# Attention block: a third normalised-row buffer and a separate landing semaphore for the final tile's store, spread and turn

A Trainium2 kernel in raw Bass, reviewed for correctness before it was run.

## The reference

~~~python
import numpy as np
import jax
import jax.numpy as jnp
def _softmax(x, axis=-1):
    return jax.nn.softmax(x, axis=axis)
def _gelu(x):
    return jax.nn.gelu(x, approximate=True)
def _silu(x):
    return jax.nn.silu(x)
def _sigmoid(x):
    return jax.nn.sigmoid(x)
def _layernorm(x, axis=-1, eps=1e-05):
    m = jnp.mean(x, axis=axis, keepdims=True)
    v = jnp.var(x, axis=axis, keepdims=True)
    return (x - m) / jnp.sqrt(v + eps)
def _scatter_add(tgt, idx, src, axis=0):
    return tgt.at[idx].add(src)
def _segment_sum(src, seg, n):
    return jax.ops.segment_sum(src, seg, n)
kernel_name = 'mk_pixart_resid_d1_seqx_r4_71a25c'
def setup_inputs(seed: int=0):
    np.random.seed(seed)
    _w = jnp.asarray
    def _rec_inputs():
        import jax
        import jax.numpy as jnp
        _rk = jax.random.key(seed)
        x = -0.0002928 + 1 * jax.random.normal(jax.random.fold_in(_rk, 1), (4, 512, 512), jnp.float32)
        _lenS = 512 - jax.random.randint(jax.random.fold_in(_rk, 7), (4,), 0, max(1, 512 // 4) + 1, jnp.int32)
        _lenS2 = 512 - jax.random.randint(jax.random.fold_in(_rk, 8), (4,), 0, max(1, 512 // 4) + 1, jnp.int32)
        _ctx_2048P = jax.random.normal(jax.random.fold_in(_rk, 11), (4, 16, 512), jnp.float32)
        _ctx_2048c = jax.random.dirichlet(jax.random.fold_in(_rk, 511), 0.3 * jnp.ones((16,), jnp.float32), (4, 512))
        _ctx_2048t = jnp.einsum('bsk,bkd->bsd', _ctx_2048c, _ctx_2048P)
        _ctx_2048t = _ctx_2048t * jax.lax.rsqrt(jnp.mean(jnp.square(_ctx_2048t)) + 1e-12) * 0.953939
        ctx_2048 = -1.39393e-06 + 0.999914 * (_ctx_2048t + 0.3 * jax.random.normal(jax.random.fold_in(_rk, 611), (4, 512, 512), jnp.float32))
        itok_B_779_1933 = jax.random.randint(jax.random.fold_in(_rk, 12), (4,), 779, 1934, jnp.int32)
        return (x, ctx_2048, itok_B_779_1933)
    x, ctx_2048, itok_B_779_1933 = _rec_inputs()
    def _L0_xcond_setup():
        import jax, jax.numpy as jnp
        import numpy as np
        NUM_HEADS = 8
        HEAD_DIM = 64
        AVG_K_LENGTH = 20
        SCALE = 1.0 / (HEAD_DIM ** 0.5 * float(np.log(AVG_K_LENGTH)))
        key = jax.random.key(seed)
        k1, k2, k3, k4 = jax.random.split(key, 4)
        B, HD, LQ, LK = (4, NUM_HEADS * HEAD_DIM, 512, 512)
        q = jax.random.normal(k1, (B, HD, LQ), dtype=jnp.float32)
        k = jax.random.normal(k2, (B, HD, LK), dtype=jnp.float32)
        v = jax.random.normal(k3, (B, HD, LK), dtype=jnp.float32)
        k_length = jax.random.randint(k4, (B,), 128, LK + 1, dtype=jnp.int32)
        return {'q': q, 'k': k, 'v': v, 'k_length': k_length}
    _L0_xcond_all = _L0_xcond_setup()
    _L0_xcond_in = {k: v for k, v in _L0_xcond_all.items() if k in ()}
    del _L0_xcond_all
    def _L0_ffn_setup():
        import jax, jax.numpy as jnp
        import numpy as np
        B, S, D = (2, 512, 512)
        E, H, TOP_K = (8, 352, 2)
        SH = 352
        ROUTED_SCALE = 2.5
        key = jax.random.key(seed)
        ks = jax.random.split(key, 8)
        std = 0.02
        return {'x': jax.random.normal(ks[0], (B, S, D), jnp.float32), 'gate_w': jax.random.normal(ks[1], (E, D), jnp.float32) * std, 'w1': jax.random.normal(ks[2], (E, D, H), jnp.float32) * std, 'w3': jax.random.normal(ks[3], (E, D, H), jnp.float32) * std, 'w2': jax.random.normal(ks[4], (E, H, D), jnp.float32) * std, 'sw1': jax.random.normal(ks[5], (D, SH), jnp.float32) * std, 'sw3': jax.random.normal(ks[6], (D, SH), jnp.float32) * std, 'sw2': jax.random.normal(ks[7], (SH, D), jnp.float32) * std}
    _L0_ffn_all = _L0_ffn_setup()
    _L0_ffn_in = {k: v for k, v in _L0_ffn_all.items() if k in ('gate_w', 'w1', 'w2', 'w3', 'sw1', 'sw2', 'sw3')}
    del _L0_ffn_all
    return {'x': x, 'ctx_2048': ctx_2048, 'itok_B_779_1933': itok_B_779_1933, 'L0_ffn_gate_w': _L0_ffn_in['gate_w'], 'L0_ffn_w1': _L0_ffn_in['w1'], 'L0_ffn_w2': _L0_ffn_in['w2'], 'L0_ffn_w3': _L0_ffn_in['w3'], 'L0_ffn_sw1': _L0_ffn_in['sw1'], 'L0_ffn_sw2': _L0_ffn_in['sw2'], 'L0_ffn_sw3': _L0_ffn_in['sw3']}
def reference(x, ctx_2048, itok_B_779_1933, L0_ffn_gate_w, L0_ffn_w1, L0_ffn_w2, L0_ffn_w3, L0_ffn_sw1, L0_ffn_sw2, L0_ffn_sw3):
    import jax
    import jax.numpy as jnp
    def _L0_xcond_ref(q, k, v, k_length):
        import jax, jax.numpy as jnp
        import numpy as np
        NUM_HEADS = 8
        HEAD_DIM = 64
        AVG_K_LENGTH = 20
        SCALE = 1.0 / (HEAD_DIM ** 0.5 * float(np.log(AVG_K_LENGTH)))
        b, hd, lq = q.shape
        lk = k.shape[-1]
        d = hd // NUM_HEADS
        qh = q.reshape(b, NUM_HEADS, d, lq)
        kh = k.reshape(b, NUM_HEADS, d, lk)
        vh = v.reshape(b, NUM_HEADS, d, lk)
        s = SCALE * jnp.log(k_length.astype(jnp.float32))[:, None, None, None]
        attn = jnp.einsum('bhdq,bhdk->bhqk', qh, kh)
        attn = jax.nn.softmax(s * attn, axis=-1)
        out = jnp.einsum('bhqk,bhdk->bhdq', attn, vh)
        return out.reshape(b, hd, lq)
    def _L0_ffn_ref(x, gate_w, w1, w2, w3, sw1, sw2, sw3):
        import jax, jax.numpy as jnp
        import numpy as np
        B, S, D = (2, 512, 512)
        E, H, TOP_K = (8, 352, 2)
        SH = 352
        ROUTED_SCALE = 2.5
        b, s, d = x.shape
        xt = x.reshape(b * s, d)
        scores = jax.nn.sigmoid(xt @ gate_w.T)
        top_scores, top_idx = jax.lax.top_k(scores, TOP_K)
        top_scores = top_scores / (jnp.sum(top_scores, axis=-1, keepdims=True) + 1e-20)
        top_scores = top_scores * ROUTED_SCALE
        combine = jnp.sum(jax.nn.one_hot(top_idx, E, dtype=xt.dtype) * top_scores[..., None], axis=1)
        h = jnp.einsum('td,edh->eth', xt, w1)
        u = jnp.einsum('td,edh->eth', xt, w3)
        y = jnp.einsum('eth,ehd->etd', jax.nn.silu(h) * u, w2)
        routed = jnp.einsum('etd,te->td', y, combine)
        shared = jax.nn.silu(xt @ sw1) * (xt @ sw3) @ sw2
        return (routed + shared).reshape(b, s, d)
    x = x + _L0_xcond_ref(_layernorm(x, axis=-1), ctx_2048, ctx_2048, itok_B_779_1933)
    x = x + _L0_ffn_ref(_layernorm(x, axis=-1), L0_ffn_gate_w, L0_ffn_w1, L0_ffn_w2, L0_ffn_w3, L0_ffn_sw1, L0_ffn_sw2, L0_ffn_sw3)
    return x
_drawn_inputs = setup_inputs
def setup_inputs(seed=0):
    import zlib
    import numpy as np
    out = dict(_drawn_inputs(seed))
    spreads = {}
    factors = {}
    for name, (base, spread) in spreads.items():
        noise = np.random.default_rng([zlib.crc32(name.encode()), seed]).standard_normal(out[name].shape)
        drawn = base * np.exp(spread * noise) if base else spread * noise
        out[name] = jnp.asarray(drawn.astype(out[name].dtype))
    for name, factor in factors.items():
        out[name] = (out[name] * factor).astype(out[name].dtype)
    return out
~~~

## The kernel before

This version passed the check below.

Parts that the change does not touch are left out, as marked.

~~~python
from contextlib import ExitStack
import numpy as np
import concourse.bass as bass
from concourse import mybir
ALU = mybir.AluOpType
ACT = mybir.ActivationFunctionType
AX = mybir.AxisListType
F32 = mybir.dt.float32
F32R = mybir.dt.float32r
BF16 = mybir.dt.bfloat16
I32 = mybir.dt.int32
U32 = mybir.dt.uint32
P = 128
EPS = 1e-5
HEADS = 8
DH = 64
SCALE = 1.0 / (DH ** 0.5 * float(np.log(20)))
def spread_blocks(sp, blocks, rows, landed):
    for a in range(4):
        sp.dma_start(blocks[a * 32:(a + 1) * 32], rows[:, bass.ts(a, P)]).then_inc(landed, 16)
def turn_blocks(nc, turned, blocks):
    return nc.vector.transpose(turned.rearrange("p c (i q) -> p q c i", q=4),
                               blocks.rearrange("p q (i c) -> p q c i", c=turned.shape[1]))
def part_sum(part):
    return 32 if part == 2 else 16
def load_part(sp, weights, part, w, landed):
    f = weights["f"][part]
# ... lines 28 to 31 left out
    H = w.shape[0]
# ... lines 33 to 50 left out
def attention_block(nc, ctx, dims, dram, keep):
    B, C, L = dims["B"], dims["C"], dims["L"]
    NH = B * HEADS
    NT = B * C // P
    KC = L // P
    def sb(name, shape, dt=F32):
        return ctx.enter_context(nc.sbuf_tensor(name, shape, dt))
    def sem(name):
        return ctx.enter_context(nc.semaphore(name))
    x1, xt = keep["x1"], keep["xt"]
    ident, ones_f = keep["ident"], keep["ones_f"]
    gate_t, logits_t, weights = keep["gate_t"], keep["logits_t"], keep["weights"]
    E, H = dims["E"], dims["H"]
    xd = [sb(f"xd{p}", [P, L]) for p in range(2)]
    kd = [sb(f"kd{p}", [P, L]) for p in range(2)]
    k_rows = [sb(f"k_rows{p}", [P, 4, P]) for p in range(2)]
    q_f = sb("q_f", [DH, L])
    q_hi = [sb(f"q_hi{p}", [P, L], F32R) for p in range(2)]
    q_lo = [sb(f"q_lo{p}", [P, L], F32R) for p in range(2)]
    k_hl = [sb(f"k_hl{p}", [P, L], F32R) for p in range(2)]
    k_h1 = [sb(f"k_h1{p}", [P, L], F32R) for p in range(2)]
    v_t = [sb(f"v_t{p}", [P, KC, 3, DH]) for p in range(2)]
    probs = [sb(f"probs{p}", [P, KC, L]) for p in range(2)]
    diag = sb("diag", [P, KC, P], F32R)
    numer = sb("numer", [P, L])
    sums_t = sb("sums_t", [P, L])
    recip_col = sb("recip_col", [P, L // 32])
    recip = sb("recip", [P, L])
    attn = sb("attn", [P, L])
    x_hat = [sb(f"x_hat{p}", [P, L]) for p in range(2)]
    x_blocks = [sb(f"x_blocks{p}", [P, 4, P]) for p in range(2)]
    x_turned = sb("x_turned", [P, KC, P])
    gate_sb = sb("gate_sb", [E, L])
    neg_ident = sb("neg_ident", [P, P])
    ones_r = sb("ones_r", [P, P], F32R)
    zeros_f = sb("zeros_f", [P, L])
    stats = [sb(f"stats{p}", [P, 6]) for p in range(2)]
    mv = [sb(f"mv{p}", [P, 2]) for p in range(2)]
    rstd = [sb(f"rstd{p}", [P, 2]) for p in range(2)]
    var_e = sb("var_e", [P, 1])
    minus_half = sb("minus_half", [P, 1])
    stats2 = sb("stats2", [P, 6])
    mv2 = sb("mv2", [P, 2])
    rstd2 = sb("rstd2", [P, 2])
    qmax = [sb(f"qmax{p}", [P, KC]) for p in range(2)]
    len_i = sb("len_i", [P, B], I32)
    len_f = sb("len_f", [P, B])
    len_ln = sb("len_ln", [P, B])
    s_pair = sb("s_pair", [P, NH // 2])
    ps_max = ctx.enter_context(nc.psum_tensor("ps_max", [P, 2, L], F32))
    ps_s = ctx.enter_context(nc.psum_tensor("ps_s", [P, KC, L], F32))
    ps_o = [ctx.enter_context(nc.psum_tensor(f"ps_o{p}", [P, L], F32)) for p in range(2)]
# ... lines 103 to 123 left out
    klo_made = sem("klo_made")
    max_ready = sem("max_ready")
    max_taken = sem("max_taken")
    diag_made = sem("diag_made")
    row_ready = sem("row_ready")
    row_made = sem("row_made")
    v_made = sem("v_made")
    s_ready = sem("s_ready")
    exp_done = sem("exp_done")
    pv_done = sem("pv_done")
    numer_made = sem("numer_made")
    sums_turned = sem("sums_turned")
    recip_made = sem("recip_made")
    attn_made = sem("attn_made")
    x1_made = sem("x1_made")
    stats2_raw = sem("stats2_raw")
    stats2_made = sem("stats2_made")
    rstd2_made = sem("rstd2_made")
    xhat_made = sem("xhat_made")
    xhat_stored = sem("xhat_stored")
    blocks_landed = sem("blocks_landed")
    blocks_turned = sem("blocks_turned")
    xt_made = sem("xt_made")
    gate_landed = sem("gate_landed")
    gate_turned = sem("gate_turned")
    gate_made = sem("gate_made")
    logits_ready = sem("logits_ready")
    logits_made = sem("logits_made")
    w_landed = [sem(f"shared_w{n}_landed") for n in (1, 3, 2)]
    whi_made = sem("shared_whi_made")
    wlo_made = sem("shared_wlo_made")
    pool_passed, act_passed, dve_passed, sp_passed = (sem(f"{e}_passed") for e in ("pool", "act", "dve", "sp"))
    x_rows = dram["x"].rearrange("b (h d) l -> (b h) d l", d=DH)
    c_rows = dram["ctx"].rearrange("b (h d) l -> (b h) d l", d=DH)
    xn_rows = dram["xn"]
    k_pairs = dram["ctx"].rearrange("b (i g j) (a f) -> (b i) a j g f", g=4, j=32, a=4)
    head_rows = [slice(0, DH), slice(DH, P)]
    def within(i, p, ahead=0):
        return not isinstance(i, int) or 0 <= 2 * i + p + ahead < NH
    block = ctx.enter_context(nc.Block("attention"))
    @block.sync
    def _(sp):
        def load(i, b):
            for p in range(2):
                if not isinstance(i, int) or i >= 1:
                    heads = 2 * i + (p - 1)
                    if not isinstance(i, int):
                        heads = sp.snap(heads)
                    sp.wait_ge(klo_made, heads)
                    sp.wait_ge(qlo_made, heads)
                    sp.wait_ge(kh1_made, heads)
                    sp.sem_inc(sp_passed, 1)
                for half in head_rows:
                    sp.dma_start(xd[p][half, :], x_rows[2 * i + p]).then_inc(x_landed[p], 16)
                for half in head_rows:
                    sp.dma_start(kd[p][half, :], c_rows[2 * i + p]).then_inc(k_landed[p], 16)
            if not isinstance(i, int) or i >= 2:
                pairs = i - 1 if isinstance(i, int) else sp.snap(i - 1)
                sp.wait_ge(v_made, pairs)
                sp.sem_inc(sp_passed, 1)
            for a in range(4):
                sp.dma_start(k_rows[b][a * 32:(a + 1) * 32, :, :], k_pairs[i, a]).then_inc(rows_landed[b], 16)
        def store(t, b):
            made, turned = t + 1, t - 1
            if not isinstance(t, int):
                made, turned = sp.snap(made), sp.snap(turned)
            sp.wait_ge(xhat_made, made)
            if not isinstance(t, int):
                sp.sem_inc(sp_passed, 1)
            if not isinstance(t, int) or t >= 2:
                sp.wait_ge(blocks_turned, turned)
            if not isinstance(t, int):
                sp.sem_inc(sp_passed, 1)
            spread_blocks(sp, x_blocks[b], x_hat[b], blocks_landed)
            sp.dma_start(xn_rows[bass.ts(t, P), :], x_hat[b][:, :]).then_inc(xhat_stored, 16)
        def load_x1(tiles):
            rows = dram["x"].rearrange("b (t p) l -> p (b t) l", p=P)
            sp.dma_start(x1[:, tiles, :], rows[:, tiles]).then_inc(x1_landed, 16)
        load(0, 0)
        sp.dma_start(len_i[:, :], dram["lengths"].partition_broadcast(P)).then_inc(len_landed, 16)
        sp.dma_start(gate_sb[:, :], dram["gate"]).then_inc(gate_landed, 16)
        load_x1(slice(0, NT // 2))
        load(1, 1)
        sp.wait_ge(consts_made, 1)
        sp.dma_start(xn_rows[NT * P:NT * P + P, :], zeros_f[:, :]).then_inc(pad_stored, 16)
        sp.dma_start(dram["out"][NT * P:NT * P + P, :], zeros_f[:, :]).then_inc(pad_stored, 16)
        load(2, 0)
        load_x1(slice(NT // 2, NT))
        load(3, 1)
        for i in range(4, 6):
            load(i, i % 2)
            store(i - 4, i % 2)
        with sp.Fori(1, (NT - 4) // 2) as k:
            for b in range(2):
                load(k * 2 + (4 + b), b)
                store(k * 2 + b, b)
        for n, w in enumerate((dram["sw1"], dram["sw3"], dram["sw2"])):
            load_part(sp, weights, n, w, w_landed[n])
        for t in range(NT - 4, NT):
            store(t, t % 2)
        sp.wait_ge(xhat_stored, 16 * NT)
        sp.wait_ge(pad_stored, 32)
    @block.gpsimd
    def _(pool):
        nc.gpsimd.memset(ident[:, :], 0.0).then_inc(ident_zero, 1)
        pool.wait_ge(ident_zero, 1)
        nc.gpsimd.affine_select(out=ident[:, :], in_=ident[:, :], compare_op=ALU.not_equal, fill=1.0, base=0,
                                pattern=[[-1, P]], channel_multiplier=1).then_inc(ident_made, 1)
        nc.gpsimd.memset(minus_half[:, :], -0.5).then_inc(ident_zero, 1)
        pool.wait_ge(ident_zero, 2)
        def inverse_sigma(made, count, mean_var, out):
            nc.gpsimd.tensor_scalar(var_e[:, :], mean_var[:, 1:2], EPS, None, ALU.add).then_inc(rstd_step, 1)
            pool.wait_ge(rstd_step, count * 2 + 1)
            nc.gpsimd.tensor_tensor(out[:, 0:1], var_e[:, :], minus_half[:, :], ALU.pow).then_inc(rstd_step, 1)
            pool.wait_ge(rstd_step, count * 2 + 2)
            pool.sem_inc(pool_passed, 1)
            nc.gpsimd.tensor_scalar(out[:, 1:2], mean_var[:, 0:1], out[:, 0:1], -1.0, ALU.mult,
                                    ALU.mult).then_inc(made, 1)
        def queries(i, p, calls):
            pool.wait_ge(stats_made, 2 * i + p + 1)
            pool.sem_inc(pool_passed, 1)
# ... lines 245 to 265 left out
        def tile_sigma(t, calls):
            if not isinstance(t, int) or t >= 1:
                pool.wait_ge(xhat_made, t)
            pool.wait_ge(stats2_made, t + 1)
# ... lines 270 to 273 left out
        def pair(i, calls):
            later = within(i, 0, 3)
            if later:
                queries(i + 1, 1, calls)
            if isinstance(i, int) and i == 1:
                pool.wait_ge(x1_landed, 32)
            if not isinstance(i, int) or i >= 1:
                add_attention(i - 1)
            if within(i, 0, 4):
                queries(i + 2, 0, calls + 1)
            if not isinstance(i, int) or i >= 1:
                tile_sigma(i - 1, calls + 2 if within(i, 0, 4) else calls + 1 if later else calls)
        pair(0, 3)
        pair(1, 5)
# ... lines 288 to 295 left out
    def _(act):
        def highs(i, p):
            act.wait_ge(k_landed[p], 32 * (i + 1))
            if not isinstance(i, int) or i >= 1:
                act.wait_ge(s_ready, 2 * (2 * i + p - 1))
            nc.scalar.activation(k_hl[p][:, :], kd[p][:, :], ACT.Copy).then_inc(khi_made, 1)
# ... lines 302 to 305 left out
            nc.scalar.activation(k_h1[p][0:DH, :], kd[p][0:DH, :], ACT.Copy).then_inc(kh1_made, 1)
        def max_row(i, p):
            act.wait_ge(row_ready, 2 * i + p + 1)
            nc.scalar.activation(q_lo[p][DH:DH + 1, :], ps_max[DH:DH + 1, 0, :], ACT.Copy).then_inc(row_made, 1)
        def exponents(i, p):
            if not isinstance(i, int) or i >= 1:
                act.wait_ge(pv_done, 2 * i + p - 1)
            for half in range(2):
                c = slice(half * KC // 2, (half + 1) * KC // 2)
                act.wait_ge(s_ready, 2 * (2 * i + p) + half + 1)
                act.sem_inc(act_passed, 1)
                nc.scalar.activation(probs[p][:, c, :], ps_s[:, c, :], ACT.Exp,
                                     scale=s_pair[:, bass.ts(i, 1)]).then_inc(exp_done, 1)
        def numerators(i, p):
            act.wait_ge(pv_done, 2 * i + p + 1)
            if not isinstance(i, int) or i >= 1:
                act.wait_ge(attn_made, i)
            rows = head_rows[p]
            nc.scalar.activation(numer[rows, :], ps_o[p][rows, :], ACT.Copy).then_inc(numer_made, 1)
        def tile_norm(t, b):
            act.wait_ge(rstd2_made, t + 1)
            if not isinstance(t, int) or t >= 1:
                act.wait_ge(xhat_stored, 16 * t)
                act.wait_ge(blocks_landed, 64 * t)
            nc.scalar.activation(x_hat[b][:, :], x1[:, bass.ts(t, 1), :].rearrange("p o l -> p (o l)"), ACT.Identity,
                                 scale=rstd2[:, 0:1], bias=rstd2[:, 1:2]).then_inc(xhat_made, 1)
        def tile_copy(t):
            act.wait_ge(blocks_turned, t + 1)
            nc.scalar.activation(xt[:, :, bass.ts(t, P)], x_turned[:, :, :], ACT.Copy).then_inc(xt_made, 1)
        def step(i, p, b):
            if within(i, p, -1):
                numerators(*((i - 1, 1) if p == 0 else (i, 0)))
            if within(i, p, 1):
                exponents(*((i, 1) if p == 0 else (i + 1, 0)))
            if within(i, p, 3):
                highs(*((i + 1, 1) if p == 0 else (i + 2, 0)))
            if within(i, p, 2):
                max_row(i + 1, p)
            if p == 0 and within(i, p, -4):
                tile_norm(i - 2, b)
            if p and within(i, p, -7):
                tile_copy(i - 3)
        def weights_high(part):
# ... lines 349 to 363 left out
        for i in range(4):
            step(i, 0, i % 2)
            step(i, 1, i % 2)
        with act.Fori(0, (NT - 6) // 2) as k:
            for b in range(2):
                step(k * 2 + (4 + b), 0, b)
                step(k * 2 + (4 + b), 1, b)
        step(NT - 2, 0, 0)
        step(NT - 2, 1, 0)
        weights_high(0)
        step(NT - 1, 0, 1)
        weights_high(1)
        step(NT - 1, 1, 1)
        numerators(NT - 1, 1)
        weights_high(2)
        tile_norm(NT - 2, 0)
        def logits(q):
            act.wait_ge(logits_ready, q + 1)
            nc.scalar.activation(logits_t[:, bass.ts(q, L)], ps_max[0:E, q % 2, :], ACT.Copy).then_inc(logits_made, 1)
        logits(0)
        tile_copy(NT - 3)
        tile_norm(NT - 1, 1)
        tile_copy(NT - 2)
        for q in range(1, dims["early_logits"]):
            logits(q)
        tile_copy(NT - 1)
    @block.vector
    def _(dve):
        nc.vector.memset(zeros_f[:, :], 0.0).then_inc(consts_made, 1)
        nc.vector.memset(ones_f[:, :], 1.0)
        for b in range(2):
            last = nc.vector.memset(v_t[b][:, :, 1, :], 1.0)
        last.then_inc(consts_made, 1)
        dve.wait_ge(consts_made, 2)
        nc.vector.tensor_copy(ones_r[:, :], ones_f[:, :])
        for p in range(2):
            nc.vector.tensor_copy(q_lo[p][DH:96, :], zeros_f[DH:96, :])
            nc.vector.tensor_copy(k_h1[p][DH:96, :], zeros_f[DH:96, :]).then_inc(consts_made, 1)
        dve.wait_ge(consts_made, 4)
        for p in range(2):
            nc.vector.tensor_scalar(k_h1[p][DH:DH + 1, :], zeros_f[DH:DH + 1, :], 1.0, None,
                                    ALU.add).then_inc(consts_made, 1)
        dve.wait_ge(ident_made, 1)
        nc.vector.tensor_scalar(neg_ident[:, :], ident[:, :], -1.0, None, ALU.mult).then_inc(consts_made, 1)
        def head_stats(i, p):
            dve.wait_ge(x_landed[p], 32 * (i + 1))
            nc.vector.bn_stats(stats[p][:, :], xd[p][:, :]).then_inc(stats_raw, 1)
            if not isinstance(i, int) or i >= 1:
                dve.wait_ge(rstd_made, 2 * i + p - 1)
            dve.wait_ge(stats_raw, 2 * i + p + 1)
            dve.sem_inc(dve_passed, 1)
            nc.vector.bn_aggr(mv[p][:, :], stats[p][:, :]).then_inc(stats_made, 1)
        def values(i, b, turns):
            dve.wait_ge(rows_landed[b], 64 * (turns + 1))
            if not isinstance(i, int) or i >= 2:
                dve.wait_ge(pv_done, 2 * i - 2)
            for p in range(2):
# ... lines 421 to 427 left out
        def spread_max(i, p):
            dve.wait_ge(max_taken, 2 * (2 * i + p) + 2)
            if not isinstance(i, int) or i >= 1 or p:
                dve.wait_ge(row_ready, 2 * i + p)
            nc.vector.tensor_tensor(diag[:, :, :], neg_ident[:, :].unsqueeze(1).to_broadcast([P, KC, P]),
                                    qmax[p][:, :].unsqueeze(2).to_broadcast([P, KC, P]),
                                    ALU.mult).then_inc(diag_made, 1)
        def turn_sums(i, p):
            dve.wait_ge(pv_done, 2 * i + p + 1)
            if not isinstance(i, int) or i >= 1:
                dve.wait_ge(recip_made, 2 * i - 1)
            nc.vector.transpose(sums_t[head_rows[p], :], ps_o[p][head_rows[1 - p], :]).then_inc(sums_turned, 1)
        def normalize(i):
            dve.wait_ge(sums_turned, 2 * i + 2)
            nc.vector.reciprocal(recip_col[:, :],
                                 sums_t[:, :].rearrange("p (b c) -> p b c", c=32)[:, :, 0]).then_inc(recip_made, 1)
            dve.wait_ge(recip_made, 2 * i + 1)
            nc.vector.transpose(recip[:, :],
                                recip_col[:, :].unsqueeze(2).to_broadcast([P, L // 32, 32])).then_inc(recip_made, 1)
            dve.wait_ge(recip_made, 2 * i + 2)
            dve.wait_ge(numer_made, 2 * i + 2)
            if not isinstance(i, int) or i >= 1:
                dve.wait_ge(x1_made, i)
            nc.vector.tensor_tensor(attn[:, :], numer[:, :], recip[:, :], ALU.mult).then_inc(attn_made, 1)
        def tile_stats(t):
            dve.wait_ge(x1_made, t + 1)
            if not isinstance(t, int) or t >= 1:
                dve.wait_ge(rstd2_made, t)
            nc.vector.bn_stats(stats2[:, :], x1[:, t, :]).then_inc(stats2_raw, 1)
            dve.wait_ge(stats2_raw, t + 1)
            dve.sem_inc(dve_passed, 1)
            nc.vector.bn_aggr(mv2[:, :], stats2[:, :]).then_inc(stats2_made, 1)
        def tile_turn(t, b):
            dve.wait_ge(blocks_landed, 64 * (t + 1))
            if not isinstance(t, int) or t >= 1:
                dve.wait_ge(xt_made, t)
            turn_blocks(nc, x_turned[:, :, :], x_blocks[b]).then_inc(blocks_turned, 1)
        head_stats(0, 0)
        head_stats(0, 1)
        dve.wait_ge(len_landed, 16)
        nc.vector.tensor_copy(len_f[:, :], len_i[:, :]).then_inc(len_cast, 1)
        take_max(0, 0, 0)
        take_max(0, 0, 1)
        spread_max(0, 0)
        dve.wait_ge(len_logged, 1)
        nc.vector.tensor_scalar(s_pair[:, :].rearrange("p (b h) -> p b h", b=B),
                                len_ln[:, :].unsqueeze(2).to_broadcast([P, B, HEADS // 2]), SCALE, None,
                                ALU.mult).then_inc(scale_made, 1)
        values(0, 0, 0)
        head_stats(1, 0)
        take_max(0, 1, 0)
        take_max(0, 1, 1)
        spread_max(0, 1)
        def step(i, p, b, turns):
            if within(i, p, -1):
                turn_sums(*((i - 1, 1) if p == 0 else (i, 0)))
            if within(i, p, 2):
                take_max(i + 1, p, 0)
            if within(i, p, 3):
                head_stats(*((i + 1, 1) if p == 0 else (i + 2, 0)))
            if within(i, p, 2):
                take_max(i + 1, p, 1)
                spread_max(i + 1, p)
            if p == 0 and within(i, p, -1):
                normalize(i - 1)
            if p and within(i, p, -2):
                tile_stats(i - 1)
            if p and within(i, p, -7):
                tile_turn(i - 3, 1 - b)
            if p and within(i, p, 1):
                values(i + 1, 1 - b, turns + b)
        for i in range(4):
# ... lines 500 to 523 left out
    def _(pe):
        def max_scores(i, p, half):
            pe.wait_ge(klo_made, 2 * i + p + 1)
            pe.wait_ge(qhi_made, 2 * i + p + 1)
            if half or p or not isinstance(i, int) or i >= 1:
                pe.wait_ge(max_taken, 2 * (2 * i + p) + half)
            if half == 0 and (p or not isinstance(i, int) or i >= 1):
                pe.wait_ge(row_made, 2 * i + p)
            for j in range(2):
                last = nc.tensor.matmul(ps_max[:, j, :], q_hi[p][:, bass.ts(2 * half + j, P)], k_hl[p][:, :],
                                        start=True, stop=True)
            last.then_inc(max_ready, 1)
        def spread_row(i, p):
            pe.wait_ge(diag_made, 2 * i + p + 1)
            nc.tensor.matmul(ps_max[:, 0, :], ones_r[:, :], diag[:, :, :], start=True,
                             stop=True).then_inc(row_ready, 1)
        def chunk_keys(k, c, rows):
            return k[0:rows, c:L:KC]
        def scores_high(i, p):
            if p or not isinstance(i, int) or i >= 1:
                pe.wait_ge(exp_done, 2 * (2 * i + p))
            for c in range(KC):
# ... lines 546 to 555 left out
        def weigh_values(i, p, b, chunks):
            for c in chunks:
                if c == 0:
                    pe.wait_ge(v_made, i + 1)
                    if not isinstance(i, int) or i >= 1:
                        pe.wait_ge(numer_made, 2 * i + p - 1)
                        pe.wait_ge(sums_turned, 2 * i + p - 1)
# ... lines 563 to 570 left out
        def step(i, p, b, turns):
            following = (i, 1) if p == 0 else (i + 1, 0)
            if within(i, p, 1):
                scores_high(*following)
# ... lines 575 to 609 left out
        for q in range(dims["early_logits"]):
# ... lines 611 to 613 left out
            for c in range(KC):
                last = nc.tensor.matmul(ps_max[0:E, q % 2, :], gate_t[:, c, :], xt[:, c, bass.ts(q, L)], start=c == 0,
                                        stop=c == KC - 1)
            last.then_inc(logits_ready, 1)
def experts_block(nc, ctx, dims, dram, keep):
    T, L, E, H = dims["T"], dims["L"], dims["E"], dims["H"]
    NT = T // P
    GROUP = 2 * P
    NS = T // GROUP
    NX = 2 * T // GROUP + E - 1
    KC = L // P
    MH = -(-H // P)
    HR = [min(P, H - m * P) for m in range(MH)]
    assert NS == 8 and NX % 2 == 1 and KC == 4 and MH == 3 and E == 8
    def sb(name, shape, dt=F32):
        return ctx.enter_context(nc.sbuf_tensor(name, shape, dt))
    def ps(name, shape, dt=F32):
        return ctx.enter_context(nc.psum_tensor(name, shape, dt))
    def sem(name):
        return ctx.enter_context(nc.semaphore(name))
# ... lines 634 to 645 left out
    y_sb = [sb(f"y_sb{j}", [P, L]) for j in range(2)]
    x_blocks = [xt[:, b, 0:2 * L].rearrange("p (j q f) -> p j q f", j=2, q=4) for b in range(2)]
    x_turned = [xt[:, 2 + b, 0:KC * GROUP].rearrange("p (c t) -> p c t", c=KC) for b in range(2)]
    slots_in = [sb(f"slots_in{p}", [P, 2, 2], U32) for p in range(2)]
# ... lines 650 to 687 left out
    S = {n: sem(n) for n in names}
    x_landed = [sem(f"rows_landed{p}") for p in range(2)]
    blocks_landed = [sem(f"blocks_landed{p}") for p in range(2)]
    w_landed = [S["w1_landed"], S["w3_landed"], S["w2_landed"]]
    out, xn, slot_table = dram["out"], dram["xn"], dram["slots"]
    block = ctx.enter_context(nc.Block("experts"))
    LAST = NS + NX - 1
    def at_least(v, bound):
        return not isinstance(v, int) or v >= bound
    def at_most(v, bound):
        return not isinstance(v, int) or v <= bound
    def run(eng, step, between=None):
        for G in range(2):
            step(G, G)
            if between is not None and G == 0:
                between()
        with eng.Fori(1, (NS - 2) // 2) as k:
# ... lines 705 to 714 left out
    def _(sp):
        def load(k, w, parts):
            for part in parts:
                if k is not None and at_least(k, 2):
                    if part < 2:
                        sp.wait_ge(S["upper_lo_made"], 2 * k - 3 + part)
                    else:
                        sp.wait_ge(S["lower_lo_made"], 2 * k - 2)
                load_part(sp, weights, part, w[part], w_landed[part])
        def load_group(s, parts):
            e = sp.value_load(group_e[0:1, bass.ds(s, 1)], min_val=0, max_val=E - 1)
            load(s + 1, [dram["w1"][e], dram["w3"][e], dram["w2"][e]], parts)
        def store(t):
            sp.wait_ge(S["y_taken"], t + 1)
            sp.dma_start(out[bass.ts(t, P), :], x1[:, t, :]).then_inc(S["out_stored"], 16)
        def spread(s, h, p):
            sp.wait_ge(x_landed[p], 32 * (h + 1))
            if at_least(s, 2):
                sp.wait_ge(S["turned"], 2 * (s - 1))
            else:
                sp.wait_ge(S["xlo_made"], 2 * NS)
            if not isinstance(s, int):
                sp.sem_inc(S["sp_passed"], 1)
            for j in range(2):
                spread_blocks(sp, x_blocks[p][:, j], x_rows[:, 2 * p + j, :], blocks_landed[p])
        with sp.Fori(0, NS - 2) as t:
            store(t)
        sp.wait_ge(S["group_made"], 1)
        load_group(0, (0, 1, 2))
        for t in range(NS - 2, 2 * NS - 4):
            store(t)
        spread(0, 0, 0)
        spread(1, 0, 1)
        load_group(1, (0, 1))
        for t in range(2 * NS - 4, 2 * NS - 2):
            store(t)
        load_group(2, (0, 1))
        spread(2, 1, 0)
        for t in range(2 * NS - 2, 2 * NS):
            store(t)
        load_group(1, (2,))
        with sp.Fori(0, (NX - 3) // 2) as k:
# ... lines 757 to 763 left out
    def _(pool):
# ... lines 765 to 781 left out
        for i in range(NT):
            for j in range(2):
                nc.gpsimd.indirect_dma_start(
                    slot_table, bass.IndirectOffsetOnAxis(ap=dest[:, j, i:i + 1], axis=0), entry[:, i, j, :],
                    None).then_inc(S["table_filled"], 16)
        pool.wait_ge(S["table_filled"], 16 * 2 * NT)
        pool.dma_start(table[:, :, :], table_dram).then_inc(S["table_landed"], 16)
        pool.wait_ge(S["table_landed"], 16)
        def slots_for(s, slots, made):
            if not isinstance(s, int):
                pool.sem_inc(S["gather_passed"], 1)
            nc.gpsimd.tensor_copy(slots[:, :, :], table[:, bass.ts(s, 2), :]).then_inc(made, 1)
        def fetch(s, h, p):
            if at_least(s, 2):
                pool.wait_ge(blocks_landed[p], 128 * h)
            slots_for(s, slots_in[p], S["ins_made"])
            pool.wait_ge(S["ins_made"], s + 1)
            pool.sem_inc(S["gather_passed"], 1)
            for j in range(2):
                nc.gpsimd.indirect_dma_start(
                    x_rows[:, 2 * p + j, :], None, xn,
                    bass.IndirectOffsetOnAxis(ap=slots_in[p][:, j, 0:1], axis=0)).then_inc(x_landed[p], 16)
        def add(s, p):
            for j in range(2):
                pool.wait_ge(S["y_taken"], 2 * (NS + s) + j + 1)
                if j or at_least(s, 1):
                    pool.wait_ge(S["add_done"], 16 * (2 * s + j))
                pool.sem_inc(S["gather_passed"], 1)
                nc.gpsimd.indirect_dma_start(
                    out, bass.IndirectOffsetOnAxis(ap=slots_out[p][:, j, 0:1], axis=0), y_sb[j][:, :], None,
                    compute_op=ALU.add).then_inc(S["add_done"], 16)
        def step(s, p, h):
# ... lines 814 to 834 left out
    def _(act):
        def split_x(G, b, j, s=None):
            if at_least(G, 2):
                act.wait_ge(S["hu_ready"], 3 * (G - 1))
            if s is None:
                source = xt[:, :, bass.ds(G * GROUP + j * P, P)]
            else:
                act.wait_ge(S["turned"], 2 * s + j + 1)
                source = x_turned[b][:, :, bass.ts(j, P)]
            nc.scalar.activation(x_hi[b][:, :, bass.ts(j, P)], source, ACT.Copy).then_inc(S["xhi_made"], 1)
        def gate(G, m):
            act.wait_ge(S["hu_ready"], 3 * G + m + 1)
# ... lines 847 to 868 left out
        for n, q in enumerate(range(dims["early_logits"], T // L)):
            act.wait_ge(S["logits_ready"], n + 1)
            nc.scalar.activation(logits_t[:, bass.ts(q, L)], ps_y[n % 2][0:E, :], ACT.Copy).then_inc(S["logits_made"], 1)
        act.wait_ge(S["logits_turned"], 1)
        nc.scalar.activation(e_neg[:, :, :], ps_r[:, 0, :].rearrange("p (i e) -> p i e", e=E), ACT.Exp,
# ... lines 874 to 876 left out
        def step(G, b, s=None, h=None):
            routed_2 = s is not None and at_least(s, -2) and at_most(s, NX - 3)
            if routed_2:
                upper_high(s + 3, 1 - b, 0)
                upper_high(s + 3, 1 - b, 1)
            if at_most(G, LAST - 1):
                gate(G + 1, 0)
            if s is not None and at_least(s, 0):
                weight_y(G, s, b)
            if s is None:
                for j in range(2):
                    split_x(G + 2, b, j)
            elif routed_2:
                for j in range(2):
                    split_x(G + 2, b, j, s + 2)
            if s is not None and at_least(s, -1) and at_most(s, NX - 2):
                lower_high(s + 2, b)
            if at_most(G, LAST - 1):
# ... lines 895 to 898 left out
    def _(dve):
        def split_x(G, b, j, s=None):
            dve.wait_ge(S["xhi_made"], 2 * G + j + 1)
            source = xt[:, :, bass.ds(G * GROUP + j * P, P)] if s is None else x_turned[b][:, :, bass.ts(j, P)]
            nc.vector.tensor_tensor(x_lo[b][:, :, bass.ts(j, P)], source, x_hi[b][:, :, bass.ts(j, P)].bitcast(F32),
                                    ALU.subtract).then_inc(S["xlo_made"], 1)
        def turn(s, h, p):
            dve.wait_ge(blocks_landed[p], 128 * (h + 1))
            for j in range(2):
                turn_blocks(nc, x_turned[p][:, :, bass.ts(j, P)], x_blocks[p][:, j]).then_inc(S["turned"], 1)
        def hidden(G, m):
            r = HR[m]
# ... lines 911 to 1001 left out
        def step(G, b, s=None, h=None):
            routed_2 = s is not None and at_least(s, -2) and at_most(s, NX - 3)
            if routed_2:
                upper_low(s + 3, 1 - b, 0)
                upper_low(s + 3, 1 - b, 1)
            if routed_2:
                turn(s + 2, h + 1, b)
            if s is None or not at_least(s, 0):
                add_x1(G)
            if at_most(G, LAST - 1):
# ... lines 1012 to 1015 left out
            elif routed_2:
                for j in range(2):
                    split_x(G + 2, b, j, s + 2)
            if s is not None and at_least(s, -1) and at_most(s, NX - 2):
                lower_low(s + 2, b)
            if at_most(G, LAST - 1):
# ... lines 1022 to 1032 left out
    def _(pe):
# ... lines 1034 to 1049 left out
        def down(G, k, p):
# ... lines 1051 to 1053 left out
            for j in range(2):
                if at_least(G, 1):
                    pe.wait_ge(S["y_taken"], 2 * G + j - 1)
                for m in range(MH):
                    pe.wait_ge(S["glo_made"], 3 * G + m + 1)
                    r, tokens = HR[m], bass.ts(j, P)
                    nc.tensor.matmul(ps_y[j][:, :], g_hi[0:r, m, tokens], hi[0:r, m, :], start=m == 0, stop=False)
                    nc.tensor.matmul(ps_y[j][:, :], g_hi[0:r, m, tokens], lo[0:r, m, :], start=False, stop=False)
# ... lines 1062 to 1065 left out
        for n, q in enumerate(range(dims["early_logits"], T // L)):
            for c in range(KC):
                last = nc.tensor.matmul(ps_y[n % 2][0:E, :], gate_t[:, c, :], xt[:, c, bass.ts(q, L)], start=c == 0,
                                        stop=c == KC - 1)
            last.then_inc(S["logits_ready"], 1)
        pe.wait_ge(S["logits_made"], late)
        for i in range(NT):
            last = nc.tensor.transpose(ps_r[:, 0, i * E:(i + 1) * E], logits_t[:, bass.ts(i, P)], ident[0:E, 0:E])
        last.then_inc(S["logits_turned"], 1)
        up(0, 0, range(MH), None, 0)
# ... lines 1076 to 1093 left out
def build(nc, ins, out):
    x = ins["x"]
    B, C, L = x.shape
    E, _, H = ins["L0_ffn_w1"].shape
    T = B * C
    NT = T // P
    NX = 2 * T // (2 * P) + E - 1
    dims = {"B": B, "C": C, "L": L, "T": T, "E": E, "H": H, "routed_scale": 2.5, "early_logits": 3}
    dram = {
# ... lines 1103 to 1105 left out
        "xn": nc.dram_tensor("xn", (T + P, L), F32, kind="Internal").ap(),
        "slots": nc.dram_tensor("slots", (NX * 2 * P, 2), U32, kind="Internal").ap(),
    }
    with ExitStack() as common:
        def sb(name, shape, dt=F32):
            return common.enter_context(nc.sbuf_tensor(name, shape, dt))
# ... lines 1112 to 1116 left out
        KC, MH = L // P, -(-H // P)
# ... lines 1118 to 1124 left out
_INS = ['x', 'ctx_2048', 'itok_B_779_1933', 'L0_ffn_gate_w', 'L0_ffn_w1', 'L0_ffn_w2', 'L0_ffn_w3', 'L0_ffn_sw1',
        'L0_ffn_sw2', 'L0_ffn_sw3']
def kernel(**inputs):
# ... lines 1128 to 1131 left out
    for name in _INS:
        a = np.ascontiguousarray(inputs[name])
        arrays[f"in_{name}_dram"] = a
        aps[name] = nc.dram_tensor(f"in_{name}_dram", a.shape, mybir.dt.from_np(a.dtype), kind="ExternalInput").ap()
    shape = inputs["x"].shape
    rows = shape[0] * shape[1]
    out = nc.dram_tensor("out_0_dram", (rows + P, shape[2]), F32, kind="ExternalOutput").ap()
# ... lines 1139 to 1142 left out
~~~

## The change

The attention block normalises sixteen tiles through two alternating `x_hat` buffers, and the last tile has to wait until the previous tile's rows have been stored and spread. This version gives the last tile its own buffer, `x_hat[2]`, so that ScalarE can normalise it as soon as its statistics are ready. Its four spread DMAs count on a new semaphore, `last_landed`, because two tiles' transfers may now overlap. The vector engine's turn of the last tile waits on that semaphore instead of `blocks_landed`.

~~~diff
--- before.py
+++ after.py
@@ -76,9 +76,9 @@
     sums_t = sb("sums_t", [P, L])
     recip_col = sb("recip_col", [P, L // 32])
     recip = sb("recip", [P, L])
     attn = sb("attn", [P, L])
-    x_hat = [sb(f"x_hat{p}", [P, L]) for p in range(2)]
+    x_hat = [sb(f"x_hat{p}", [P, L]) for p in range(3)]
     x_blocks = [sb(f"x_blocks{p}", [P, 4, P]) for p in range(2)]
     x_turned = sb("x_turned", [P, KC, P])
     gate_sb = sb("gate_sb", [E, L])
     neg_ident = sb("neg_ident", [P, P])
@@ -141,8 +141,9 @@
     rstd2_made = sem("rstd2_made")
     xhat_made = sem("xhat_made")
     xhat_stored = sem("xhat_stored")
     blocks_landed = sem("blocks_landed")
+    last_landed = sem("last_landed")
     blocks_turned = sem("blocks_turned")
     xt_made = sem("xt_made")
     gate_landed = sem("gate_landed")
     gate_turned = sem("gate_turned")
@@ -182,9 +183,9 @@
                 sp.wait_ge(v_made, pairs)
                 sp.sem_inc(sp_passed, 1)
             for a in range(4):
                 sp.dma_start(k_rows[b][a * 32:(a + 1) * 32, :, :], k_pairs[i, a]).then_inc(rows_landed[b], 16)
-        def store(t, b):
+        def store(t, b, rows):
             made, turned = t + 1, t - 1
             if not isinstance(t, int):
                 made, turned = sp.snap(made), sp.snap(turned)
             sp.wait_ge(xhat_made, made)
@@ -193,10 +194,10 @@
             if not isinstance(t, int) or t >= 2:
                 sp.wait_ge(blocks_turned, turned)
             if not isinstance(t, int):
                 sp.sem_inc(sp_passed, 1)
-            spread_blocks(sp, x_blocks[b], x_hat[b], blocks_landed)
-            sp.dma_start(xn_rows[bass.ts(t, P), :], x_hat[b][:, :]).then_inc(xhat_stored, 16)
+            spread_blocks(sp, x_blocks[b], x_hat[rows], blocks_landed if rows < 2 else last_landed)
+            sp.dma_start(xn_rows[bass.ts(t, P), :], x_hat[rows][:, :]).then_inc(xhat_stored, 16)
         def load_x1(tiles):
             rows = dram["x"].rearrange("b (t p) l -> p (b t) l", p=P)
             sp.dma_start(x1[:, tiles, :], rows[:, tiles]).then_inc(x1_landed, 16)
         load(0, 0)
@@ -211,17 +212,17 @@
         load_x1(slice(NT // 2, NT))
         load(3, 1)
         for i in range(4, 6):
             load(i, i % 2)
-            store(i - 4, i % 2)
+            store(i - 4, i % 2, i % 2)
         with sp.Fori(1, (NT - 4) // 2) as k:
             for b in range(2):
                 load(k * 2 + (4 + b), b)
-                store(k * 2 + b, b)
+                store(k * 2 + b, b, b)
         for n, w in enumerate((dram["sw1"], dram["sw3"], dram["sw2"])):
             load_part(sp, weights, n, w, w_landed[n])
         for t in range(NT - 4, NT):
-            store(t, t % 2)
+            store(t, t % 2, 2 if t == NT - 1 else t % 2)
         sp.wait_ge(xhat_stored, 16 * NT)
         sp.wait_ge(pad_stored, 32)
     @block.gpsimd
     def _(pool):
@@ -323,9 +324,9 @@
             rows = head_rows[p]
             nc.scalar.activation(numer[rows, :], ps_o[p][rows, :], ACT.Copy).then_inc(numer_made, 1)
         def tile_norm(t, b):
             act.wait_ge(rstd2_made, t + 1)
-            if not isinstance(t, int) or t >= 1:
+            if not isinstance(t, int) or t >= 1 and b < 2:
                 act.wait_ge(xhat_stored, 16 * t)
                 act.wait_ge(blocks_landed, 64 * t)
             nc.scalar.activation(x_hat[b][:, :], x1[:, bass.ts(t, 1), :].rearrange("p o l -> p (o l)"), ACT.Identity,
                                  scale=rstd2[:, 0:1], bias=rstd2[:, 1:2]).then_inc(xhat_made, 1)
@@ -381,9 +382,9 @@
             act.wait_ge(logits_ready, q + 1)
             nc.scalar.activation(logits_t[:, bass.ts(q, L)], ps_max[0:E, q % 2, :], ACT.Copy).then_inc(logits_made, 1)
         logits(0)
         tile_copy(NT - 3)
-        tile_norm(NT - 1, 1)
+        tile_norm(NT - 1, 2)
         tile_copy(NT - 2)
         for q in range(1, dims["early_logits"]):
             logits(q)
         tile_copy(NT - 1)
@@ -457,9 +458,12 @@
             dve.wait_ge(stats2_raw, t + 1)
             dve.sem_inc(dve_passed, 1)
             nc.vector.bn_aggr(mv2[:, :], stats2[:, :]).then_inc(stats2_made, 1)
         def tile_turn(t, b):
-            dve.wait_ge(blocks_landed, 64 * (t + 1))
+            if isinstance(t, int) and t == NT - 1:
+                dve.wait_ge(last_landed, 64)
+            else:
+                dve.wait_ge(blocks_landed, 64 * (t + 1))
             if not isinstance(t, int) or t >= 1:
                 dve.wait_ge(xt_made, t)
             turn_blocks(nc, x_turned[:, :, :], x_blocks[b]).then_inc(blocks_turned, 1)
         head_stats(0, 0)
~~~

## The check

The check is the build for the chip, then a run in the instruction-level simulator with its race detector on. The run must end, and the outputs must be finite and agree with the reference within bounds. The ways it can end:

A. it passes
B. a data race: two accesses to the same memory (SBUF, PSUM or DRAM) that nothing orders, a PSUM bank conflict among them
C. a semaphore race: a wait that different increments can meet, or an increment or clear that is not ordered with a wait and can change what the wait sees
D. deadlock or hang: instructions wait on each other for ever, whether the build finds the cycle, the simulator stops, or the run times out
E. NaN or inf turns up in an output or on the way
F. wrong values: finite, but they differ from the reference by more than the check allows
G. a read of memory that was never written or still holds another tile's data, or an access out of bounds
H. the build refuses the kernel: no space, an operand or instruction that the hardware rules do not allow, or a check of the builder such as low-precision accumulation
I. the chip stops the program with an error

## The review, before the run

With the given shapes NT = 16, so the last tile is t = 15. Only the tail's ordering changes.

**x_hat[2].** It is written once, by `tile_norm(NT - 1, 2)`. The condition parses as `not isinstance(t, int) or (t >= 1 and b < 2)`, so among the calls with t >= 1 only that one skips the two waits. No earlier DMA reads this buffer. Its readers are the five DMAs of `store(15, 1, 2)`, issued after `sp.wait_ge(xhat_made, made)` with made = 16. Safe.

**x_hat[0] and x_hat[1].** `tile_norm(14, 0)` still waits for `xhat_stored` 224 and `blocks_landed` 896, so every transfer of tiles 0 to 13 has landed. Nothing writes either buffer afterwards.

**x_blocks[1].** This is the most suspicious place, because it remains double-buffered. `store(15)` keeps `sp.wait_ge(blocks_turned, turned)` with turned = 14. Turns 0 to 13 are therefore complete, including tile 13, the previous user of this buffer. Turn 13 itself waited for its spread to land, so both the old read and the old write are ordered before the new spread.

**blocks_landed.** It now receives 15 × 64 = 960. Turn 14 waits for 64 × 15 = 960, and tile 15 adds nothing to it. Had the last spread stayed on this semaphore, tile 15's increments could have filled turn 14's count while tile 14 was still landing. The Trainium skill's DMA page ("DMA: Bandwidth & Descriptors") describes that danger for in-flight transfers sharing a semaphore. The separate semaphore closes it.

**last_landed.** Four DMAs of 16 make 64, and turn 15 waits for 64. It has one set of increments and one wait. `rows < 2` selects it only for the last store, and `t == NT - 1` selects the wait. The tail's turn call is not shown. The step function's turns end at tile 12, so the last call should carry a plain integer.

**xhat_stored.** Stores 14 and 15 can now overlap on this semaphore. The only wait that can see both is `sp.wait_ge(xhat_stored, 16 * NT)` = 256, which is the full total. The ACT wait at 224 finishes before store 14 can be issued, because that store needs `xhat_made` 15.

**rstd2, stats2, x1.** `tile_sigma(15)` waits for `xhat_made` 15, so tile 14 has finished reading `rstd2` before Pool rewrites it. `tile_norm(15)` still waits for `rstd2_made` 16, which covers the `x1` data through the statistics chain.

**x_turned and xt.** Turn 15 still waits for `xt_made` 15, and `tile_copy` still waits for `blocks_turned`. Unchanged.

**Deadlock.** ACT reaches `tile_norm(15)` after `tile_copy(13)`. That needs turn 13, which needs spread 13, which is issued before store 15 in SP's order. The change only removes waits from ACT and moves the last turn's wait to `last_landed`, and there is no cycle.

**Loop coverage.** Stores are 0 and 1, then k = 1..5 giving tiles 2 to 11, then 12 to 15. All call sites pass the third argument.

**DRAM.** The final SP wait covers all `xn` rows before the experts block gathers them.

**Space.** This deserves the least trust, because the shared allocation is partly hidden. The attention buffers total about 79.4 KB before the change, plus 2,048 bytes. The kept tensors come to about 127 KB if `x1` and `xt` take 32 KiB each, logits 8 KiB, and one set of f/hi/lo weights 51 KiB. The sum is about 208,600 bytes. The Trainium skill's SBUF page gives about 208 KiB usable, which is 212,992, so roughly 4 KB should remain. One extra semaphore should not exhaust the 256 on the core, of which some are reserved. PSUM still uses eight banks.

**Numerics.** The arithmetic and layouts are identical, and `x_hat[2]` is fully written before it is read.

Chances: A 89%, B 3%, C 2%, D 1%, E 0.5%, F 1%, G 0.5%, H 2.5%, I 0.5%.

Forecast: A

## The result

The version passed the check.

## An earlier try

An earlier version of this change failed with a semaphore race:

~~~text
SemaphoreRace: SP (I-372) increments semaphore 144:blocks_landed from 960 to 976 and is not ordered after DVE (I-1759)'s wait for it >= 960, which can be met by SP (I-365) (incremented it to 912), SP (I-366) (incremented it to 928), SP (I-367) (incremented it to 944), SP (I-368) (incremented it to 960) and also by SP (I-366) (incremented it to 928), SP (I-367) (incremented it to 944), SP (I-368) (incremented it to 960) and this update: on hardware the wait may pass after either.
~~~

From that version to this one:

~~~diff
--- before.py
+++ after.py
@@ -136,18 +136,19 @@
     recip_made = sem("recip_made")
     attn_made = sem("attn_made")
     x1_made = sem("x1_made")
     stats2_raw = sem("stats2_raw")
     stats2_made = sem("stats2_made")
     rstd2_made = sem("rstd2_made")
     xhat_made = sem("xhat_made")
     xhat_stored = sem("xhat_stored")
     blocks_landed = sem("blocks_landed")
+    last_landed = sem("last_landed")
     blocks_turned = sem("blocks_turned")
     xt_made = sem("xt_made")
     gate_landed = sem("gate_landed")
     gate_turned = sem("gate_turned")
     gate_made = sem("gate_made")
     logits_ready = sem("logits_ready")
     logits_made = sem("logits_made")
     w_landed = [sem(f"shared_w{n}_landed") for n in (1, 3, 2)]
     whi_made = sem("shared_whi_made")
@@ -188,19 +189,19 @@
             if not isinstance(t, int):
                 made, turned = sp.snap(made), sp.snap(turned)
             sp.wait_ge(xhat_made, made)
             if not isinstance(t, int):
                 sp.sem_inc(sp_passed, 1)
             if not isinstance(t, int) or t >= 2:
                 sp.wait_ge(blocks_turned, turned)
             if not isinstance(t, int):
                 sp.sem_inc(sp_passed, 1)
-            spread_blocks(sp, x_blocks[b], x_hat[rows], blocks_landed)
+            spread_blocks(sp, x_blocks[b], x_hat[rows], blocks_landed if rows < 2 else last_landed)
             sp.dma_start(xn_rows[bass.ts(t, P), :], x_hat[rows][:, :]).then_inc(xhat_stored, 16)
         def load_x1(tiles):
             rows = dram["x"].rearrange("b (t p) l -> p (b t) l", p=P)
             sp.dma_start(x1[:, tiles, :], rows[:, tiles]).then_inc(x1_landed, 16)
         load(0, 0)
         sp.dma_start(len_i[:, :], dram["lengths"].partition_broadcast(P)).then_inc(len_landed, 16)
         sp.dma_start(gate_sb[:, :], dram["gate"]).then_inc(gate_landed, 16)
         load_x1(slice(0, NT // 2))
         load(1, 1)
@@ -452,19 +453,22 @@
         def tile_stats(t):
             dve.wait_ge(x1_made, t + 1)
             if not isinstance(t, int) or t >= 1:
                 dve.wait_ge(rstd2_made, t)
             nc.vector.bn_stats(stats2[:, :], x1[:, t, :]).then_inc(stats2_raw, 1)
             dve.wait_ge(stats2_raw, t + 1)
             dve.sem_inc(dve_passed, 1)
             nc.vector.bn_aggr(mv2[:, :], stats2[:, :]).then_inc(stats2_made, 1)
         def tile_turn(t, b):
-            dve.wait_ge(blocks_landed, 64 * (t + 1))
+            if isinstance(t, int) and t == NT - 1:
+                dve.wait_ge(last_landed, 64)
+            else:
+                dve.wait_ge(blocks_landed, 64 * (t + 1))
             if not isinstance(t, int) or t >= 1:
                 dve.wait_ge(xt_made, t)
             turn_blocks(nc, x_turned[:, :, :], x_blocks[b]).then_inc(blocks_turned, 1)
         head_stats(0, 0)
         head_stats(0, 1)
         dve.wait_ge(len_landed, 16)
         nc.vector.tensor_copy(len_f[:, :], len_i[:, :]).then_inc(len_cast, 1)
         take_max(0, 0, 0)
         take_max(0, 0, 1)
~~~

## Which parts matter

Each of these was run through the same check:

- the change without its part at lines 385 to 461 (from `tile_norm(NT - 1, 1)`) of the kernel before: read memory that it had not written, or went out of bounds ("RuntimeError: Attempt to read data for sbuf tensor x_hat2 (id: 48) accessed memory that's uninitialized")

## Why

NT is 4 · 512 / 128 = 16, so the last tile is 15 and the one before it is 14.

**The landing count.** Each spread issues four DMAs of 16, so tile t raises `blocks_landed` by 64. Turn 14 waits for 64 · 15 = 960. Before the change, `tile_norm(15, 1)` ran `act.wait_ge(blocks_landed, 64 * t)`, also 960. It did so before raising `xhat_made` to 16, and `store(15)` waits for that value. Tile 15's transfers therefore began only after tile 14's had all landed. That wait looked like buffer protection, but it also ordered the increments.

The change drops that wait for the last tile, so stores 14 and 15 may overlap. The earlier try left both on `blocks_landed` and failed. The message gives four increments reaching 912, 928, 944 and 960, which are tile 14's four steps from 896. It then gives one from 960 to 976, which is tile 15's first. The DVE wait for 960 could be met with one of tile 14's transfers still missing and tile 15's first in its place. Turn 14 could then have read `x_blocks[0]` before all of it had landed.

This version routes tile 15 to its own count: `blocks_landed if rows < 2 else last_landed`. `blocks_landed` now ends at 960, and `last_landed` receives 4 · 16 = 64, exactly what `dve.wait_ge(last_landed, 64)` asks. Store and wait must change together. If the turn had kept `64 * (t + 1)` it would have waited for 1024 against 960, a hang (not run).

**Writer and reader of `x_hat[2]`.** Only `tile_norm(NT - 1, 2)` writes it, and the store reads it through `2 if t == NT - 1 else t % 2`. The run without the part from `tile_norm(NT - 1, 1)` left out this write, and the turn's new wait with it. It stopped on an uninitialised read of `x_hat2`. The index must agree on both engines. That run stopped before it could show anything about the turn's wait.

**`x_blocks[1]`.** `x_blocks` still has two slots. `sp.wait_ge(blocks_turned, turned)` with turned = 14 holds tile 15's spread until turn 13 has read the slot. ACT's `tile_copy(NT - 3)`, which needs `blocks_turned` 14, also stands before `tile_norm(NT - 1, 2)`. A slip in one of these would probably be covered by the other (not run).

**`xhat_stored`.** Tiles 14 and 15 still share it while both may be in flight. The only wait either can meet is `sp.wait_ge(xhat_stored, 16 * NT)`, the full 256. ACT's last wait on it, 224 in `tile_norm(14, 0)`, precedes `xhat_made` 15 and so precedes store 14. A wait for 240 with both in flight would have had the same ambiguity (not run).

**`rstd2`.** Pool's `pool.wait_ge(xhat_made, t)` with t = 15 keeps tile 14's scale and bias until they have been read.

**Not settled.** By the code, `x_hat[1]` is already free at that point: ACT's wait in `tile_norm(14, 0)` for 224 and 896 covers tile 13's transfers. The third buffer may not be needed for correctness (not run). No run left out `and b < 2`; with the waits kept, the last tile should only start later (not run). No timing is shown.

## On a chip

The Trainium skill's page "DMA: Bandwidth & Descriptors" says a DMA's engines finish independently and that two transfers in flight on one semaphore can fill each other's count, so the order in which tiles 14 and 15 land may vary on a chip; the waits above, by the code, hold for any order. Nothing shown is a chip run, and nothing shown says whether the earlier start of the last tile saves time.

## The review in hindsight

The forecast was right, and the deciding step was the paragraph on `blocks_landed`: "Had the last spread stayed on this semaphore, tile 15's increments could have filled turn 14's count while tile 14 was still landing." The earlier try failed in exactly that way, at the value 960 the review had counted. It also checked the sibling `xhat_stored`, which still carries both tiles, and found that only the full total is waited for.

The place it trusted least was the SBUF space, estimated at about 4 KB to spare from partly hidden allocations. The build's success closes that worry without confirming the estimate.

One thing was left unsaid. The review noted that tile 13's transfers have landed by `tile_norm(14, 0)`, but did not draw the conclusion that `x_hat[1]` is then free as well. That would have shown the hazard of the dropped wait to be the semaphore's count rather than the row buffer.

## What to carry to other kernels

When a change removes a wait because a new buffer makes it unnecessary, check what else the wait ordered: here it also kept the next tile's DMA increments off a count that another engine was still waiting for. For each semaphore that now takes increments from two transfers in flight, list every wait that increments of both can meet and check whether it asks for their full total; one remedy where it does not is to give the later transfer its own semaphore, and to move its wait with it. When one tile gets its own buffer, check that its writer and all its readers select the same index.
